# A change to a kernel

A Trainium2 kernel in Tile. Each change is traced through the code before it is run; then its result is given, and at the end why.

## The inputs

From the reference program:

~~~python
kernel_name = 'mk_decoder_postln_d1_seqx_r4_93de76'
~~~

The reference program's inputs, by name, type and shape:

~~~text
x: float32 [8, 256, 512]
ctx_2048: float32 [8, 256, 512]
L0_attn_Wq: float32 [512, 512]
L0_attn_Wk: float32 [512, 512]
L0_attn_Wv: float32 [512, 512]
L0_attn_Wo: float32 [512, 512]
L0_attn_Wdown: float32 [32, 32]
L0_attn_Wup: float32 [32, 32]
L0_xattn_decay: float32 [1, 16, 1]
L0_ffn_gate_cp: float32 [8134]
L0_ffn_up_cp: float32 [8134]
L0_ffn_down_cp: float32 [8134]
~~~

## The kernel

This version passes the check below.

~~~python
from contextlib import ExitStack
import numpy as np
import concourse.bass as bass
import concourse.tile as tile
from concourse import mybir
from concourse.masks import make_identity
from concourse._compat import with_exitstack
F32 = mybir.dt.float32
U32 = mybir.dt.uint32
AF = mybir.ActivationFunctionType
ALU = mybir.AluOpType
AX = mybir.AxisListType
PSUM = bass.MemoryType.PSUM
P = 128
B, T, D = 8, 256, 512
NH, DH = 16, 32
NT = B * T
DC = D // P
INTER = 2048
NCTRL = INTER * D * 10 // 1289
EPS = 1e-5
GT = 512
NG = NT // GT
TC = GT // P
ND = 4
NTILE = INTER // P
NSUM = 8
NSEG = 4
ROT = 244
WIN = 11
STEP, SPAN = 8, 129
RAW = 4 * WIN
K2 = 64
CH = 64
BASE = (
    (0, 0, 0, 0),
    (1, 1, 2, 1),
    (3, 3, 4, 4),
    (5, 5, 6, 6),
    (7, 7, 8, 8),
    (9, 9, 10, 9),
    (12, 11, 12, 11),
    (13, 13, 13, 13),
)
ALONE = (1070, 1135, 1477, 2003, 2025, 2047)
F32_MAX = float(np.finfo(np.float32).max)
def ffn_plan():
    n = INTER * D
    t = np.linspace(0.0, NCTRL - 1.0, n, dtype=np.float64)
    step = (NCTRL - 1.0) / (n - 1.0)
    period = (n - 1.0) / (NCTRL - 1.0)
    piece = np.clip(np.floor(t).astype(np.int64), 0, NCTRL - 2)
    first = (-(float(INTER) * np.arange(D))) % period
    first[first == 0] = period
    order = np.roll(np.argsort(first, kind="stable"), -ROT)
    outs, bounds = [], []
    exact = np.full(INTER, -1)
    for d in range(ND):
        rows = order[d * P : (d + 1) * P]
        lead = first[rows[0]]
        at = first[rows] + np.where(first[rows] < lead - 1e-9, period, 0.0)
        wins = []
        for j in range(-1, 18):
            b = np.clip(np.ceil(at + period * j - 1e-9).astype(int), 0, INTER)
            if b.max() > 0 and b.min() < INTER:
                wins.append((b.min(), b.max()))
                exact[b.min() : b.max()] = d
        outs.append(rows)
        bounds.append(wins)
    copies, perm = [], []
    for d in range(ND):
        todo = sorted(int(h) for h in outs[d])
        runs = []
        for r in range(26):
            m = [h for h in todo if h % 26 == r]
            while m:
                c = 1
                while c < len(m) and m[c] == m[0] + 26 * c:
                    c += 1
                runs.append((m[0], c))
                m = m[c:]
        runs.sort(key=lambda x: (x[1], x[0] // 26, x[0]))
        while runs:
            h0, c = runs.pop(0)
            best = []
            for nxt in [x for x in runs if x[1] == c]:
                dr, chain = nxt[0] - h0, [nxt]
                while (h0 + dr * (len(chain) + 1), c) in runs:
                    chain.append((h0 + dr * (len(chain) + 1), c))
                if len(chain) > len(best):
                    best = chain
            for x in best:
                runs.remove(x)
            dr = best[0][0] - h0 if best else 0
            copies.append((len(perm), h0, len(best) + 1, dr, c))
            for a in range(len(best) + 1):
                perm += [h0 + dr * a + 26 * m for m in range(c)]
        outs[d] = np.array(perm[d * P :])
    kg = piece.reshape(INTER, D)
    knots = [np.flatnonzero(np.diff(kg[i])) + 1 for i in range(INTER)]
    lows = [min(max(STEP * t - 1, 0), SPAN - WIN) for t in range(NTILE)]
    lows = [[a + SPAN * s for s in range(4)] for a in lows]
    may = [[t for t in range(NTILE) if all(any(a <= b <= a + WIN for a in lows[t]) for b in k)] for k in knots]
    segs = []
    for wins in bounds:
        edges = [0] + [x for w in wins for x in w] + [INTER]
        segs.append([(edges[2 * s], edges[2 * s + 1]) for s in range(len(wins) + 1)])
    seg_of = [
        np.array([next(s for s, (a, b) in enumerate(segs[d] + [(0, INTER)]) if a <= i < b) for i in range(INTER)])
        for d in range(ND)
    ]
    def covers(u, d):
        return range(BASE[u][d], BASE[u][d] + NSEG - (u == 0))
    def sums_for(i, d):
        if i in ALONE:
            return [0]
        return [u for u in range(NSUM) if all(e == d or seg_of[e][i] in covers(u, e) for e in range(ND))]
    room = P // ND // NSUM
    held = {(t, d, u): [] for t in range(NTILE) for d in range(ND) for u in range(NSUM)}
    choices = [
        [(t, d, u) for t in may[i] for d in ((exact[i],) if exact[i] >= 0 else range(ND)) for u in sums_for(i, d)]
        for i in range(INTER)
    ]
    def place(i, seen):
        for k in choices[i]:
            if k in seen:
                continue
            seen.add(k)
            if len(held[k]) < room:
                held[k].append(i)
                return True
            for other in list(held[k]):
                if any(k2 not in seen for k2 in choices[other]):
                    held[k].remove(other)
                    if place(other, seen):
                        held[k].append(i)
                        return True
                    held[k].append(other)
        return False
    for i in sorted(range(INTER), key=lambda i: len(choices[i])):
        assert place(i, set())
    def nodes(a, b):
        x = np.arange(a, b, dtype=np.float64)
        if b - a <= 4:
            at = np.concatenate([x, np.full(4 - len(x), float(a))])
            return at, np.eye(max(len(x), 1), 4)[: len(x)]
        at = (a + b - 1) / 2.0 - (b - 1 - a) / 2.0 * np.cos(np.pi * (np.arange(4) + 0.5) / 4)
        f = np.ones((len(x), 4))
        for k in range(4):
            for m in range(4):
                if m != k:
                    f[:, k] *= (x - at[m]) / (at[k] - at[m])
        return at, f
    def taps(sample, k):
        f = sample * step - k
        b = np.stack(
            [
                -0.5 * f + f**2 - 0.5 * f**3,
                1.0 - 2.5 * f**2 + 1.5 * f**3,
                0.5 * f + 2.0 * f**2 - 1.5 * f**3,
                -0.5 * f**2 + 0.5 * f**3,
            ]
        )
        return b, np.stack([np.clip(k + a, 0, NCTRL - 1) for a in (-1, 0, 1, 2)])
    parts = [
        np.array([sorted(held[t, d, u])[m] for d in range(ND) for m in range(room) for u in range(NSUM)])
        for t in range(NTILE)
    ]
    up_b = np.zeros((4, P, INTER // 2))
    up_i = np.zeros((4, P, INTER // 2), np.int64)
    mom = np.zeros((P, DC, 2, 64))
    for t in range(NTILE):
        places = [(np.arange(WIN)[:, None] + np.array(lows[t], dtype=np.float64)).reshape(-1)]
        inside = []
        edges = [0] + [x for a in lows[t] for x in (a, min(a + WIN, D))] + [D]
        for s in range(5):
            a, b = edges[2 * s], edges[2 * s + 1]
            inside.append(min(a, D - 1))
            at = np.full(4, float(inside[-1]))
            if b > a:
                at, f = nodes(a, b)
                for c in (s - 1, s):
                    lo, hi = max(a, c * P), min(b, (c + 1) * P)
                    if 0 <= c < DC and lo < hi:
                        mom[lo - c * P : hi - c * P, c, s - c, t :: NTILE] = f[lo - a : hi - a]
                assert a >= (s - 1) * P and b <= (s + 1) * P
            places.append(at)
        places = np.concatenate(places)
        rows = parts[t][None, :]
        within = np.concatenate([np.minimum(places[:RAW], D - 1).astype(int), np.repeat(inside, 4)])[:, None]
        b, i = taps(rows * D + places[:, None], piece[rows * D + within])
        b = b * (places < D)[None, :, None]
        at = slice(t % 2 * K2, (t % 2 + 1) * K2), slice(t // 2 * P, (t // 2 + 1) * P)
        up_b[:, at[0], at[1]], up_i[:, at[0], at[1]] = b, i
    fact = [[nodes(a, b) if b > a else (np.full(4, float(min(a, INTER - 1))), None) for a, b in s] for s in segs]
    dn_b = np.zeros((4, P, (NTILE + ND) * P))
    dn_i = np.zeros((4, P, (NTILE + ND) * P), np.int64)
    sums = np.zeros((P, NTILE, K2))
    alone = {}
    for t in range(NTILE):
        rows = parts[t]
        for d in range(ND):
            q = slice(d * 32, (d + 1) * 32)
            sample = outs[d][None, :] * INTER + rows[q, None]
            dn_b[:, q, t * P : (t + 1) * P], dn_i[:, q, t * P : (t + 1) * P] = taps(sample, piece[sample])
        for p, i in enumerate(rows):
            u = p % NSUM
            r = t % NSUM + NSUM * (p // NSUM)
            for d in range(ND):
                if d == p // 32:
                    continue
                s = seg_of[d][i]
                if i in ALONE:
                    free = [s for s in range(NSEG) if s not in covers(0, d) or segs[d][s][0] == segs[d][s][1]]
                    taken = alone.setdefault(d, [])
                    taken.append(i)
                    x = free[(len(taken) - 1) // 4] * 4 + (len(taken) - 1) % 4
                    sums[r, t // NSUM * NSUM + u, x * ND + d] = 1.0
                else:
                    x = (s - BASE[u][d]) * 4 + np.arange(4)
                    sums[r, t // NSUM * NSUM + u, x * ND + d] = fact[d][s][1][i - segs[d][s][0]]
    for u in range(NSUM):
        for d in range(ND):
            col = slice((NTILE + d) * P, (NTILE + d + 1) * P)
            for s in range(NSEG):
                a, b = segs[d][BASE[u][d] + s]
                at, inner = fact[d][BASE[u][d] + s][0], np.full(4, min(a, INTER - 1))
                if u == 0 and (s not in covers(0, d) or a == b):
                    at, inner = np.zeros(4), np.zeros(4, np.int64)
                    for k in range(min(4, len(alone[d]))):
                        at[k] = inner[k] = alone[d].pop(0)
                r = ((u % 2 * 16 + s * 4 + np.arange(4)) * 4 + u // 2)[:, None]
                c = np.arange(col.start, col.stop)[None, :]
                inner = piece[outs[d][None, :] * INTER + inner[:, None]]
                dn_b[:, r, c], dn_i[:, r, c] = taps(outs[d][None, :] * INTER + at[:, None], inner)
    assert not any(alone.values())
    return lows, mom, up_b, up_i, dn_b, dn_i, sums, copies, perm
def chunked(*parts):
    return np.ascontiguousarray(np.stack([a.reshape(4, P, -1, CH).transpose(2, 1, 0, 3) for a in parts], 2))
def blocks(a):
    o = np.zeros((P, P), np.float32)
    for j in range(0, P, DH):
        o[j : j + DH, j : j + DH] = a
    return o
class Ordered:
    class Engine:
        def __init__(self, tc, engine):
            self.tc, self.engine = tc, engine
        def __getattr__(self, name):
            f = getattr(self.engine, name)
            return lambda *a, **k: self.tc.keep_in_program_order(f(*a, **k))
    def __init__(self, tc):
        for name in ("tensor", "vector", "scalar", "gpsimd", "sync"):
            setattr(self, name, self.Engine(tc, getattr(tc.nc, name)))
@with_exitstack
def decoder_kernel(ctx: ExitStack, tc: tile.TileContext, x, xT, ctxT, wq, wkT, wvT, woT, wdownT, wup, decay, up_taps, down_taps, mom_f, sum_f, out, plan):
    nc = tc.nc
    scale = 1.0 / float(np.sqrt(DH))
    lows, copies = plan
    const = ctx.enter_context(tc.tile_pool(name="const", bufs=1, side="left"))
    small = ctx.enter_context(tc.tile_pool(name="small", bufs=4, side="left"))
    rows = ctx.enter_context(tc.tile_pool(name="rows", bufs=6, side="left"))
    ps_big = ctx.enter_context(tc.tile_pool(name="ps_big", bufs=4, space=PSUM))
    ps_mm = ctx.enter_context(tc.tile_pool(name="ps_mm", bufs=4, space=PSUM))
    ident = const.tile([P, P], F32, name="ident")
    make_identity(nc, ident)
    neghalf = const.tile([P, 4], F32, name="neghalf")
    nc.gpsimd.memset(neghalf, -0.5)
    x2 = const.tile([P, NT // P, D], F32, name="x2")
    wg = const.tile([P, INTER // 2], F32, name="wg")
    wu = const.tile([P, INTER // 2], F32, name="wu")
    wd = const.tile([P, (NTILE + ND) * P], F32, name="wd")
    done = ExitStack()
    last = done.enter_context(tc.tile_pool(name="last", bufs=1, side="right"))
    mid = ExitStack()
    att = mid.enter_context(tc.tile_pool(name="att", bufs=1, side="right"))
    first = ExitStack()
    early = first.enter_context(tc.tile_pool(name="early", bufs=1, side="right"))
    nc = Ordered(tc)
    units, chains = [], []
    def slot():
        for c in list(chains):
            if next(c, c) is c:
                chains.remove(c)
    def fill(n):
        for i in range(n):
            if units:
                next(units[0][1])
                units[0][2] -= 1
                if not units[0][2]:
                    units.pop(0)
            if i % 2:
                slot()
                some_taps()
    def norm_plain(h, s, o, other=None):
        nm = small.tile([P, 1], F32, tag="nm", name="nm")
        nc.vector.tensor_scalar(nm, s, -1.0 / D, None, ALU.mult)
        yield
        ss = small.tile([P, 1], F32, tag="ss", name="ss")
        nc.scalar.activation(o if other is None else other, h, AF.Square, bias=nm, accum_out=ss)
        yield
        va = small.tile([P, 1], F32, tag="va", name="va")
        nc.gpsimd.tensor_scalar(va, ss, 1.0 / D, EPS, ALU.mult, ALU.add)
        rs = small.tile([P, 1], F32, tag="rs", name="rs")
        nc.gpsimd.tensor_tensor(rs, va, neghalf[:, 0:1], ALU.pow)
        yield
        nc.vector.tensor_scalar(o, h, nm, rs, ALU.add, ALU.mult)
    def norm_wide(h, s, o):
        nm = small.tile([P, 1], F32, tag="nm", name="nm")
        nc.vector.tensor_scalar(nm, s, -1.0 / D, None, ALU.mult)
        mx = small.tile([P, 1], F32, tag="mx", name="mx")
        nc.vector.tensor_reduce(mx, h, AX.X, ALU.max, apply_absolute_value=True)
        yield
        nc.vector.tensor_scalar(mx, mx, 1.0, None, ALU.max)
        c = small.tile([P, 1], F32, tag="c", name="c")
        nc.vector.reciprocal(c, mx)
        nmc = small.tile([P, 1], F32, tag="nmc", name="nmc")
        nc.vector.tensor_tensor(nmc, nm, c, ALU.mult)
        ce = small.tile([P, 1], F32, tag="ce", name="ce")
        nc.vector.tensor_scalar(ce, c, c, EPS, ALU.mult, ALU.mult)
        t = small.tile([P, 1], F32, tag="t", name="t")
        nc.vector.tensor_scalar(t, mx, 2.0**-70, None, ALU.mult)
        yield
        ss = small.tile([P, 1], F32, tag="ss", name="ss")
        nc.scalar.activation(o, h, AF.Square, bias=nmc, scale=c, accum_out=ss)
        yield
        va = small.tile([P, 1], F32, tag="va", name="va")
        nc.vector.tensor_scalar(va, ss, 1.0 / D, ce, ALU.mult, ALU.add)
        rs = small.tile([P, 1], F32, tag="rs", name="rs")
        nc.gpsimd.tensor_tensor(rs, va, neghalf[:, 0:1], ALU.pow)
        tt = small.tile([P, 1], F32, tag="tt", name="tt")
        nc.vector.tensor_scalar(tt, t, t, ss, ALU.mult, ALU.mult)
        ok = small.tile([P, 1], F32, tag="ok", name="ok")
        nc.vector.tensor_scalar(ok, tt, F32_MAX * 2.0**-140, c, ALU.is_le, ALU.mult)
        yield
        rc = small.tile([P, 1], F32, tag="rc", name="rc")
        nc.vector.tensor_tensor(rc, rs, ok, ALU.mult)
        nc.vector.tensor_scalar(o, h, nm, rc, ALU.add, ALU.mult)
    folded, qkvs, rs, sums, xs, yTs = {}, {}, {}, {}, {}, {}
    def taps():
        todo = [(up_taps, s, (wg, wu)) for s in range(INTER // 2 // CH)]
        todo += [(down_taps, s, (wd,)) for s in range(wd.shape[1] // CH)]
        loaded = []
        for at in range(len(todo) + 1):
            if at < len(todo):
                src, s, ws = todo[at]
                c = att.tile([P, 3, 4, CH], F32, tag="taps", name="taps", bufs=2)
                nc.sync.dma_start(out=c[:, : len(ws) + 1], in_=src[s])
                loaded.append(c)
            if at:
                _, s, ws = todo[at - 1]
                c = loaded.pop(0)
                for j, w in enumerate(ws):
                    c4 = c[:, j + 1]
                    nc.gpsimd.tensor_tensor(c4, c4, c[:, 0], ALU.mult)
                    nc.gpsimd.tensor_tensor(c4[:, 0:2, :], c4[:, 0:2, :], c4[:, 2:4, :], ALU.add)
                    nc.gpsimd.tensor_tensor(w[:, s * CH : (s + 1) * CH], c4[:, 0, :], c4[:, 1, :], ALU.add)
            yield
    def some_taps():
        made[0] += 0.62
        while made[0] >= 1:
            made[0] -= 1
            next(weights, None)
    weights, made = taps(), [0]
    def group_tiles(g):
        pool, tag = (att, "odd") if g % 2 else (early, "even")
        return [pool.tile([P, DC, GT], F32, tag=f"{n}_{tag}", name=f"{n}_g") for n in "qkv"]
    def load_x(g):
        xT_g = early.tile([P, DC, GT], F32, tag="xT", name="xT_g")
        nc.sync.dma_start(out=xT_g, in_=xT[:, g * GT : (g + 1) * GT].rearrange("(c p) t -> p c t", p=P))
        return xT_g
    def evict_qkv(g, name, m, ps):
        o = qkvs[g]["qkv".index(name)][:, m, :]
        if name == "q":
            nc.scalar.mul(o, ps, scale)
        elif name == "k":
            nc.vector.tensor_copy(o, ps)
        else:
            nc.scalar.copy(o, ps)
    def project(g, name, m, xT_g):
        ps = ps_mm.tile([P, GT], F32, tag="mm", name=f"ps_{name}")
        for c in range(DC):
            if name == "v":
                lhsT, rhs = xT_g[:, c, m * P : (m + 1) * P], folded[name][:, c, :]
            else:
                lhsT, rhs = folded[name][:, c, m * P : (m + 1) * P], xT_g[:, c, :]
            nc.tensor.matmul(ps, lhsT=lhsT, rhs=rhs, start=(c == 0), stop=(c == DC - 1))
            if c < DC - 1:
                yield
        evict_qkv(g, name, m, ps)
        yield
    def projections(g, xT_g):
        qkvs[g] = group_tiles(g)
        return [[name, project(g, name, m, xT_g), DC] for name in "qkv" for m in range(DC)]
    def recur(n):
        r = last.tile([P, DC, T], F32, tag="r", name="r", bufs=2)
        nc.sync.dma_start(out=r, in_=ctxT[:, n * T : (n + 1) * T].rearrange("(c p) t -> p c t", p=P))
        rs[n] = r
        yield
        yield
        nc.gpsimd.tensor_tensor(r, r, r, ALU.mult)
        yield
        yield
        for ch in range(DC):
            nc.vector.tensor_tensor_scan(
                r[:, ch, :], dec[:, ch : ch + 1].to_broadcast([P, T]), r[:, ch, :], 0.0, ALU.mult, ALU.add
            )
            yield
    def scores(s):
        g, bb, quad = steps[s]
        qT, kT, _ = qkvs[g]
        t0 = bb * T
        sc = [ps_big.tile([P, 2, T], F32, tag="big", name="sc") for _ in range(4)]
        for qc in range(2):
            for j in range(4):
                at = slice(j * DH, (j + 1) * DH)
                nc.tensor.matmul(
                    sc[j][:, qc, :],
                    lhsT=qT[at, quad, t0 + qc * P : t0 + (qc + 1) * P],
                    rhs=kT[at, quad, t0 : t0 + T],
                    start=True,
                    stop=True,
                )
        return sc
    def exponentials(s, j, sc):
        g, bb, quad = steps[s]
        n = g * 2 + bb
        if n not in sums:
            sums[n] = small.tile([P, 2, NH], F32, tag="sums", name="sums")
        h = quad * 4 + j
        nmax = small.tile([P, 2], F32, tag="nmax", name="nmax")
        nc.vector.tensor_reduce(nmax, sc, AX.X, ALU.max, negate=True)
        e = att.tile([P, 2, T], F32, tag="e", name="e", bufs=6)
        for qc in range(2):
            nc.scalar.activation(
                e[:, qc, :], sc[:, qc, :], AF.Exp, bias=nmax[:, qc : qc + 1], accum_out=sums[n][:, qc, h : h + 1]
            )
        return e
    def transposed(e):
        tr = ps_mm.tile([P, 2, T], F32, tag="mm", name="tr_e")
        for kc in range(2):
            for qc in range(2):
                nc.tensor.transpose(tr[:, kc, qc * P : (qc + 1) * P], e[:, qc, kc * P : (kc + 1) * P], ident)
        return tr
    def evicted(tr, copy):
        eT = att.tile([P, 2, T], F32, tag="eT", name="eT", bufs=4)
        copy(eT, tr)
        return eT
    def weighted(s, eTs, av):
        g, bb, quad = steps[s]
        v_g = qkvs[g][2]
        for kc in range(2):
            for j in range(4):
                h = quad * 4 + j
                nc.tensor.matmul(
                    av[j * DH : (j + 1) * DH, quad % 2, :],
                    lhsT=v_g[:, bb * 2 + kc, h * DH : (h + 1) * DH],
                    rhs=eTs[j][:, kc, :],
                    start=(kc == 0),
                    stop=(kc == 1),
                )
    def load_rows(n):
        xs[n] = []
        for qc in range(2):
            x_t = rows.tile([P, D], F32, tag="row", name="x_t")
            r0 = (n * 2 + qc) * P
            nc.sync.dma_start(out=x_t, in_=x[r0 : r0 + P, :])
            xs[n].append(x_t)
    def output(n, qc):
        ps = ps_mm.tile([P, D], F32, tag="mm", name="ps_o")
        for c in range(DC):
            nc.tensor.matmul(
                ps,
                lhsT=yTs[n][c // 2][:, c % 2, qc * P : (qc + 1) * P],
                rhs=w_o[:, c, :],
                start=(c == 0),
                stop=(c == DC - 1),
            )
            if c < DC - 1:
                yield
        h1 = rows.tile([P, D], F32, tag="row", name="h1")
        s1 = small.tile([P, 1], F32, tag="s1", name="s1")
        nc.vector.scalar_tensor_tensor(h1, ps, 1.0, xs[n][qc], ALU.mult, ALU.add, accum_out=s1)
        chains.append(norms(n, qc, h1, s1))
        yield
    def norms(n, qc, h1, s1):
        x1 = rows.tile([P, D], F32, tag="row", name="x1")
        yield from norm_plain(h1, s1, x1)
        tr = ps_mm.tile([P, D], F32, tag="mm", name="tr_r")
        for c in range(DC):
            nc.tensor.transpose(tr[:, c * P : (c + 1) * P], rs[n][:, c, qc * P : (qc + 1) * P], ident)
        yield
        h2 = rows.tile([P, D], F32, tag="row", name="h2")
        s2 = small.tile([P, 1], F32, tag="s2", name="s2")
        nc.vector.scalar_tensor_tensor(h2, tr, 1.0, x1, ALU.add, ALU.mult, accum_out=s2)
        yield from norm_wide(h2, s2, x2[:, n * 2 + qc, :])
    bd_down = early.tile([P, P], F32, name="bd_down")
    bd_up = early.tile([P, P], F32, name="bd_up")
    dec = const.tile([P, DC], F32, name="dec")
    bd_qk = early.tile([P, P], F32, name="bd_qk")
    bd_vo = early.tile([P, P], F32, name="bd_vo")
    w_q = early.tile([P, DC, D], F32, name="w_q")
    w_k = early.tile([P, DC, D], F32, name="w_k")
    w_v = early.tile([P, DC, D], F32, name="w_v")
    w_o = last.tile([P, DC, D], F32, name="w_o")
    folded.update(q=w_q, k=w_k, v=w_v)
    xT_g = early.tile([P, DC, GT], F32, tag="xT", name="xT_g")
    for c in range(DC):
        nc.sync.dma_start(out=w_k[:, c, :], in_=wkT[c * P : (c + 1) * P, :])
        nc.scalar.dma_start(out=xT_g[:, c, :], in_=xT[c * P : (c + 1) * P, 0:GT])
    nc.scalar.dma_start(out=bd_down, in_=wdownT)
    nc.scalar.dma_start(out=bd_up, in_=wup)
    nc.scalar.dma_start(out=dec, in_=decay)
    raw_q = att.tile([P, DC, D], F32, tag="q_odd", name="raw_q")
    nc.sync.dma_start(out=raw_q, in_=wq.rearrange("(c p) i -> p c i", p=P))
    nc.sync.dma_start(out=w_v, in_=wvT.rearrange("(c p) i -> p c i", p=P))
    raw_o = att.tile([P, DC, D], F32, tag="k_odd", name="raw_o")
    nc.sync.dma_start(out=raw_o, in_=woT.rearrange("(c p) i -> p c i", p=P))
    idle = rows.tile([P, D], F32, tag="row", name="idle")
    nc.vector.memset(idle, 1.0)
    ps = ps_mm.tile([P, D], F32, tag="mm", name="ps_idle")
    for n in (D, D, D // 2):
        nc.tensor.matmul(ps[:, :n], lhsT=idle[:, :P], rhs=idle[:, :n], start=True, stop=True)
    NQ = NH // 4
    steps = [(g, bb, quad) for g in range(NG) for bb in range(GT // T) for quad in range(NQ)]
    qkvs[0] = group_tiles(0)
    ks = [ps_big.tile([P, GT], F32, tag="big", name="ps_k0") for _ in range(DC)]
    for c in range(DC):
        for m in range(DC):
            nc.tensor.matmul(
                ks[m], lhsT=w_k[:, c, m * P : (m + 1) * P], rhs=xT_g[:, c, :], start=(c == 0), stop=(c == DC - 1)
            )
    ps = ps_mm.tile([P, 2, P], F32, tag="mm", name="ps_bd")
    nc.tensor.matmul(ps[:, 0, :], lhsT=bd_down, rhs=bd_down, start=True, stop=True)
    nc.tensor.matmul(ps[:, 1, :], lhsT=bd_up, rhs=bd_down, start=True, stop=True)
    nc.vector.tensor_copy(bd_qk, ps[:, 0, :])
    nc.scalar.copy(bd_vo, ps[:, 1, :])
    for m in range(DC):
        evict_qkv(0, "k", m, ks[m])
    for m in range(DC):
        ps = ps_mm.tile([P, D], F32, tag="mm", name="ps_wq")
        for o in range(DC):
            nc.tensor.matmul(
                ps[:, o * P : (o + 1) * P], lhsT=raw_q[:, o, m * P : (m + 1) * P], rhs=bd_qk, start=True, stop=True
            )
        (nc.vector.tensor_copy if m % 2 else nc.scalar.copy)(w_q[:, m, :], ps)
    for name in "qv":
        for m in range(DC):
            for _ in project(0, name, m, xT_g):
                pass
    xT_g = load_x(1)
    chains.append(recur(0))
    sc = scores(0)
    es = [exponentials(0, j, sc[j]) for j in range(4)]
    for m in range(DC):
        ps = ps_mm.tile([P, D], F32, tag="mm", name="ps_wo")
        nc.tensor.matmul(ps, lhsT=bd_vo, rhs=raw_o[:, m, :], start=True, stop=True)
        (nc.vector.tensor_copy if m % 2 else nc.scalar.copy)(w_o[:, m, :], ps)
    slot()
    ffn = {}
    def open_inputs():
        pool = ctx.enter_context(tc.tile_pool(name="inputs", bufs=1, side="left"))
        ffn["pool"] = pool
        ffn["mom"] = mid.enter_context(tc.tile_pool(name="mom", bufs=1, side="right"))
        ffn["dram"] = ctx.enter_context(tc.tile_pool(name="dram", bufs=2, space=bass.MemoryType.DRAM))
        ffn["mf"] = pool.tile([P, DC, 2, K2], F32, name="mf")
        nc.sync.dma_start(out=ffn["mf"], in_=mom_f)
    xgs, reads = {}, []
    def windows(xd, xt, xg):
        past = SPAN * ND - D
        nc.sync.dma_start(out=xd[4 * (SPAN - past) + 3 :: 4, :], in_=xt[:past, 0, :])
        for h, odd, n, j0 in ((0, 0, NTILE // 2 - 1, 1), (1, NTILE - 1, NTILE // 2 - 1, 0)):
            for t, m, j in ((odd, 1, odd // 2), (2 * j0 + h, n, j0)):
                step = 4 * (lows[t + 2][0] - lows[t][0]) if m > 1 else 0
                from_ = bass.AP(xd.tensor, xd.offset + 4 * lows[t][0] * GT, [[GT, RAW], [step * GT, m], [1, GT]])
                nc.sync.dma_start(out=xg[h * K2 : h * K2 + RAW, j : j + m, :], in_=from_)
    def moments(md, xg):
        for h in range(2):
            to = h * K2 + RAW
            from_ = bass.AP(md.tensor, md.offset + h * GT, [[NTILE * GT, 20], [2 * GT, NTILE // 2], [1, GT]])
            nc.sync.dma_start(out=xg[to : to + 20], in_=from_)
    def inputs(b):
        pool, mf = ffn["pool"], ffn["mf"]
        xt = pool.tile([P, DC, GT], F32, tag="x2T", name="x2T")
        xd = ffn["dram"].tile([4 * SPAN, GT], F32, tag="xd", name="xd")
        md = ffn["dram"].tile([1, 20 * NTILE, GT], F32, tag="md", name="md")
        xg = pool.tile([P, NTILE // 2, GT], F32, tag="xg", name="xg", bufs=2)
        xgs[b] = xg
        for c in range(DC):
            tr = ps_mm.tile([P, GT], F32, tag="mm", name="tr_x2")
            for t in range(TC):
                nc.tensor.transpose(tr[:, t * P : (t + 1) * P], x2[:, b * TC + t, c * P : (c + 1) * P], ident)
            (nc.vector.tensor_copy if c % 2 else nc.scalar.copy)(xt[:, c, :], tr)
            nc.gpsimd.dma_start(out=xd[c : 4 * (P - 1 - c) + c + 1 : 4, :], in_=xt[c:, c, :])
            if c:
                row = 4 * (SPAN - c) + c - 1
                nc.sync.dma_start(out=xd[row : row + 4 * c - 3 : 4, :], in_=xt[:c, c, :])
            yield
        if b > 1:
            reads.append(lambda: windows(xd, xt, xg))
        else:
            windows(xd, xt, xg)
        mo = ffn["mom"].tile([P, ND, GT], F32, tag="fin", name="mom")
        ps = {}
        for c in range(DC):
            for s in (c, c + 1):
                if s // 2 not in ps:
                    ps[s // 2] = ps_mm.tile([P, GT], F32, tag="mm", name="ps_mom")
                at = slice(s % 2 * K2, (s % 2 + 1) * K2)
                nc.tensor.matmul(
                    ps[s // 2][at, :],
                    lhsT=mf[:, c, s - c, :],
                    rhs=xt[:, c, :],
                    start=(s == c + 1 or c == 0),
                    stop=(s == c or c == DC - 1),
                )
            if c == 1:
                nc.vector.tensor_copy(mo[:, 0, :], ps[0])
            if c == DC - 1:
                nc.vector.tensor_copy(mo[:, 1, :], ps[1])
                nc.scalar.copy(mo[:K2, 2, :], ps[2][:K2, :])
                nc.gpsimd.dma_start(out=md[:, : 2 * P].rearrange("h (c p) t -> (h p) c t", p=P), in_=mo[:, :2, :])
                nc.gpsimd.dma_start(out=md[0, 2 * P :], in_=mo[:K2, 2, :])
                if b > 1:
                    reads.append(lambda: moments(md, xg))
                else:
                    moments(md, xg)
            yield
    pending = None
    for s, (g, bb, quad) in enumerate(steps):
        n = g * 2 + bb
        if quad == 0 and bb == 0:
            if g + 1 < NG:
                units += projections(g + 1, xT_g)
            else:
                first.close()
                open_inputs()
                units += [["i", inputs(0), 2 * DC], ["i", inputs(1), 2 * DC]]
        if quad == 0 and n:
            load_rows(n - 1)
            o = [["o", output(n - 1, qc), DC] for qc in range(2)]
            if bb and g + 1 < NG:
                units[1:1] = o[:1]
                units.append(o[1])
            else:
                units[1:1] = o
            chains.append(recur(n))
        more = s + 1 < len(steps)
        if more and steps[s + 1][0] != g:
            while any(u[0] != "o" for u in units):
                fill(4)
            if g + 2 < NG:
                xT_g = load_x(g + 2)
        if more:
            sc = scores(s + 1)
        after = []
        def ahead(j):
            if more:
                after.append(exponentials(s + 1, j, sc[j]))
        if quad % 2:
            rec = small.tile([P, 2, 8], F32, tag="rec", name="rec")
            nc.vector.reciprocal(rec, sums[n][:, :, quad // 2 * 8 : quad // 2 * 8 + 8])
            wide = att.tile([P, 2, 8, DH], F32, tag="wide", name="wide")
            nc.vector.tensor_copy(wide, rec.unsqueeze(3).to_broadcast([P, 2, 8, DH]))
        tr0 = transposed(es[0])
        ahead(0)
        eTs = [evicted(tr0, nc.vector.tensor_copy)]
        tr1 = transposed(es[1])
        tr2 = transposed(es[2])
        if pending is not None:
            y, av = pending
            nc.vector.tensor_tensor(y, av, y, ALU.mult)
            pending = None
        eTs.append(evicted(tr1, nc.scalar.copy))
        ahead(1)
        eTs.append(evicted(tr2, nc.vector.tensor_copy))
        fill(2)
        tr3 = transposed(es[3])
        ahead(2)
        eTs.append(evicted(tr3, nc.scalar.copy))
        ahead(3)
        fill(6 if g + 1 < NG else 2)
        if quad % 2:
            tr = ps_mm.tile([P, 2, T], F32, tag="mm", name="tr_rec")
            for q in range(2):
                for qc in range(2):
                    nc.tensor.transpose(
                        tr[:, q, qc * P : (qc + 1) * P],
                        wide[:, qc, q * 4 : q * 4 + 4, :].rearrange("p h r -> p (h r)"),
                        ident,
                    )
            y = last.tile([P, 2, T], F32, tag="yT", name="yT", bufs=4)
            nc.scalar.copy(y, tr)
            yTs.setdefault(n, []).append(y)
        else:
            av = ps_mm.tile([P, 2, T], F32, tag="mm", name="av")
        weighted(s, eTs, av)
        if quad % 2:
            pending = y, av
        es = after
    y, av = pending
    nc.vector.tensor_tensor(y, av, y, ALU.mult)
    nc.scalar.activation(neghalf[:, 3:4], neghalf[:, 2:3], AF.Silu)
    for _ in weights:
        pass
    mid.close()
    load_rows(NG * 2 - 1)
    units += [["o", output(NG * 2 - 1, qc), DC] for qc in range(2)]
    work = ctx.enter_context(tc.tile_pool(name="work", bufs=2, side="left"))
    sf = work.tile([P, NTILE, K2], F32, name="sf", bufs=1)
    nc.sync.dma_start(out=sf, in_=sum_f)
    made[0] = -1e9
    inters, ys, sorted_, xps, nats = {}, {}, {}, {}, {}
    def gate_up(b, j):
        pgs, pus = [], []
        for w, pool, tag, to in ((wg, ps_mm, "mm", pgs), (wu, ps_big, "big", pus)):
            for h in range(2):
                at = slice(h * K2, (h + 1) * K2)
                ps = pool.tile([P, GT], F32, tag=tag, name="pg" if w is wg else "pu")
                nc.tensor.matmul(ps, lhsT=w[at, j * P : (j + 1) * P], rhs=xgs[b][at, j, :], start=True, stop=True)
                to.append(ps)
        for h in range(2):
            sg = work.tile([P, GT], F32, tag="sg", name="sg")
            nc.scalar.activation(sg, pgs[h], AF.Silu)
            inter = work.tile([P, GT], F32, tag="inter", name="inter", bufs=NTILE)
            nc.vector.tensor_tensor(inter, pus[h], sg, ALU.mult)
            inters[b, 2 * j + h] = inter
    def gather(b, t):
        g, r = t // NSUM, t % NSUM
        if not r:
            nats[b, g] = work.tile([P, NSUM, GT], F32, tag=f"nat{g}", name="nat", bufs=1)
        nc.sync.dma_start(out=nats[b, g][r::NSUM], in_=inters[b, t])
    def exact(b, t):
        if t == 0:
            ys[b] = [ps_big.tile([P, GT], F32, tag="big", name=f"y{d}") for d in range(ND)]
        for d in range(ND):
            q = slice(d * 32, (d + 1) * 32)
            nc.tensor.matmul(
                ys[b][d], lhsT=wd[q, t * P : (t + 1) * P], rhs=inters[b, t][q, :], start=(t == 0), stop=False
            )
    def into_sums(b, v):
        if v == 0:
            sorted_[b] = late.tile([P, ND, GT], F32, tag="fin", name="fin")
        acc = ps_mm.tile([P, GT], F32, tag="mm", name="ps_s")
        for g in range(NTILE // NSUM):
            for a in range(2):
                u = 2 * v + a
                nc.tensor.matmul(
                    acc[a * K2 : (a + 1) * K2, :],
                    lhsT=sf[:, g * NSUM + u, :],
                    rhs=nats[b, g][:, u, :],
                    start=(g == 0),
                    stop=(g == NTILE // NSUM - 1),
                )
        o = work.tile([P, GT], F32, tag="inter", name="sum", bufs=NTILE)
        (nc.vector.tensor_copy if v % 2 else nc.scalar.copy)(o, acc)
        nc.gpsimd.dma_start(out=sorted_[b][v::ND], in_=o)
    def finish(b):
        y = late.tile([P, ND, GT], F32, tag="ys", name="ys")
        for d in range(ND):
            nc.tensor.matmul(
                ys[b][d],
                lhsT=wd[:, (NTILE + d) * P : (NTILE + d + 1) * P],
                rhs=sorted_[b][:, d, :],
                start=False,
                stop=True,
            )
            (nc.vector.tensor_copy if d % 2 else nc.scalar.copy)(y[:, d, :], ys[b][d])
        ys[b] = y
    def outcome(b, t):
        tr = ps_mm.tile([P, D], F32, tag="mm", name="tr_y")
        for d in range(ND):
            nc.tensor.transpose(tr[:, d * P : (d + 1) * P], ys[b][:, d, t * P : (t + 1) * P], ident)
        yield
        h3 = rows.tile([P, D], F32, tag="row", name="h3")
        s3 = small.tile([P, 1], F32, tag="s3", name="s3")
        nc.vector.scalar_tensor_tensor(h3, tr, 1.0, xps[b][:, t, :], ALU.mult, ALU.add, accum_out=s3)
        yield from norm_plain(h3, s3, h3, tr)
        r0 = (b * TC + t) * P
        nc.sync.dma_start(out=out[r0 : r0 + P, :], in_=h3)
    def residual(b):
        xp = late.tile([P, TC, D], F32, tag="x2p", name="x2p")
        xps[b] = xp
        i = 0
        for at, h0, n, dr, m in copies:
            for a in range(n):
                nc.gpsimd.tensor_copy(
                    xp[:, :, at + a * m : at + (a + 1) * m],
                    x2[:, b * TC : (b + 1) * TC, h0 + dr * a : h0 + dr * a + 26 * (m - 1) + 1 : 26],
                )
                i += 1
                if i % 6 == 0:
                    yield
    def settle():
        while chains:
            slot()
    for b in range(NG):
        if 0 < b < NG - 1:
            units.append(["i", inputs(b + 1), 2 * DC])
            fill(DC)
        for j in range(NTILE // 2):
            gate_up(b, j)
            gather(b, 2 * j)
            gather(b, 2 * j + 1)
            if b:
                slot()
            if b and j == 2:
                fill(DC)
        if b == 0:
            fill(2 * DC)
        while reads:
            reads.pop(0)()
        for t in range(NTILE):
            exact(b, t)
            if b and t == 0:
                chains += [outcome(b - 1, c) for c in range(TC)]
            slot()
            if b == 0 and t < 5:
                slot()
            if b == 0 and t == 4:
                settle()
                done.close()
                late = ffn["mom"] = ctx.enter_context(tc.tile_pool(name="late", bufs=1, side="right"))
            if t == 7:
                settle()
                chains.append(residual(b))
                for v in range(NSUM // 2):
                    into_sums(b, v)
        assert not units
        finish(b)
    chains += [outcome(NG - 1, t) for t in range(TC)]
    settle()
    mid.close()
def kernel(
    x,
    ctx_2048,
    L0_attn_Wq,
    L0_attn_Wk,
    L0_attn_Wv,
    L0_attn_Wo,
    L0_attn_Wdown,
    L0_attn_Wup,
    L0_xattn_decay,
    L0_ffn_gate_cp,
    L0_ffn_up_cp,
    L0_ffn_down_cp,
):
    import concourse.bacc as bacc
    from concourse.bass_utils import run_bass_kernel_spmd
    x = np.asarray(x).reshape(NT, D)
    lows, mom, up_b, up_i, dn_b, dn_i, sums, copies, perm = ffn_plan()
    pad = np.zeros((4, P, -dn_b.shape[2] % CH))
    dn_b, dn_i = np.concatenate([dn_b, pad], 2), np.concatenate([dn_i, pad.astype(np.int64)], 2)
    ins = {
        "x": x,
        "xT": x.T,
        "ctxT": np.asarray(ctx_2048).reshape(NT, D).T,
        "wq": L0_attn_Wq,
        "wkT": np.asarray(L0_attn_Wk).T,
        "wvT": np.asarray(L0_attn_Wv).T,
        "woT": np.asarray(L0_attn_Wo).T,
        "wdownT": blocks(np.asarray(L0_attn_Wdown).T),
        "wup": blocks(L0_attn_Wup),
        "decay": np.repeat(np.asarray(L0_xattn_decay).reshape(NH), DH).reshape(DC, P).T,
        "up_taps": chunked(up_b.astype(np.float32), np.asarray(L0_ffn_gate_cp)[up_i], np.asarray(L0_ffn_up_cp)[up_i]),
        "down_taps": chunked(dn_b.astype(np.float32), np.asarray(L0_ffn_down_cp)[dn_i]),
        "mom_f": mom.astype(np.float32),
        "sum_f": sums.astype(np.float32),
    }
    nc = bacc.Bacc("TRN2", target_bir_lowering=False, num_devices=1)
    arrays, args = {}, []
    for name, a in ins.items():
        a = np.ascontiguousarray(a)
        arrays[f"in_{name}"] = a
        args.append(nc.dram_tensor(f"in_{name}", a.shape, mybir.dt.from_np(a.dtype), kind="ExternalInput").ap())
    args.append(nc.dram_tensor("out_0", (NT, D), F32, kind="ExternalOutput").ap())
    with tile.TileContext(nc) as tc:
        decoder_kernel(tc, *args, (lows, copies))
    r = run_bass_kernel_spmd(nc, [arrays], core_ids=[0])
    return r.results[0]["out_0"][:, np.argsort(perm)].reshape(B, T, D)
~~~

## The check

Each version is built for the chip and then run in the instruction-level simulator with its race detector on. The run must end, and the outputs must be finite and agree with the reference within bounds. A version can fail by a data race, a semaphore race, a deadlock, NaN or inf, wrong values, a read of memory that it has not written, or a refusal by the build. The simulator fills memory that was never written with NaN and refuses most reads of bytes that still belong to an earlier tile. Tile gives a tile its slot at its first write; tiles of one tag take their slots in the order in which the code first writes them, while other ready work may be reordered; a deadlock over slots is found when the kernel is built.

## Change 1, to the kernel above

~~~diff
--- before.py
+++ after.py
@@ -710,7 +710,7 @@
     sf = work.tile([P, NTILE, K2], F32, name="sf", bufs=1)
     nc.sync.dma_start(out=sf, in_=sum_f)
     made[0] = -1e9
-    inters, ys, sorted_, xps, nats = {}, {}, {}, {}, {}
+    inters, ys, sorted_, xps, nats, late_chains = {}, {}, {}, {}, {}, []
     def gate_up(b, j):
         pgs, pus = [], []
         for w, pool, tag, to in ((wg, ps_mm, "mm", pgs), (wu, ps_big, "big", pus)):
@@ -732,12 +732,18 @@
         nc.sync.dma_start(out=nats[b, g][r::NSUM], in_=inters[b, t])
     def exact(b, t):
         if t == 0:
-            ys[b] = [ps_big.tile([P, GT], F32, tag="big", name=f"y{d}") for d in range(ND)]
-        for d in range(ND):
-            q = slice(d * 32, (d + 1) * 32)
-            nc.tensor.matmul(
-                ys[b][d], lhsT=wd[q, t * P : (t + 1) * P], rhs=inters[b, t][q, :], start=(t == 0), stop=False
-            )
+            ys[b] = [ps_big.tile([P, D], F32, tag="big", name=f"y{c}") for c in range(TC)]
+        for i in range(TC):
+            for d in range(ND):
+                c = (i + d) % TC
+                q = slice(d * 32, (d + 1) * 32)
+                nc.tensor.matmul(
+                    ys[b][c][:, d * P : (d + 1) * P],
+                    lhsT=inters[b, t][q, c * P : (c + 1) * P],
+                    rhs=wd[q, t * P : (t + 1) * P],
+                    start=(t == 0 and i == 0),
+                    stop=False,
+                )
     def into_sums(b, v):
         if v == 0:
             sorted_[b] = late.tile([P, ND, GT], F32, tag="fin", name="fin")
@@ -756,26 +762,25 @@
         (nc.vector.tensor_copy if v % 2 else nc.scalar.copy)(o, acc)
         nc.gpsimd.dma_start(out=sorted_[b][v::ND], in_=o)
     def finish(b):
-        y = late.tile([P, ND, GT], F32, tag="ys", name="ys")
-        for d in range(ND):
-            nc.tensor.matmul(
-                ys[b][d],
-                lhsT=wd[:, (NTILE + d) * P : (NTILE + d + 1) * P],
-                rhs=sorted_[b][:, d, :],
-                start=False,
-                stop=True,
-            )
-            (nc.vector.tensor_copy if d % 2 else nc.scalar.copy)(y[:, d, :], ys[b][d])
-        ys[b] = y
+        for c in range(TC):
+            for d in range(ND):
+                nc.tensor.matmul(
+                    ys[b][c][:, d * P : (d + 1) * P],
+                    lhsT=sorted_[b][:, d, c * P : (c + 1) * P],
+                    rhs=wd[:, (NTILE + d) * P : (NTILE + d + 1) * P],
+                    start=False,
+                    stop=(d == ND - 1),
+                )
+            chain = outcome(b, c)
+            next(chain)
+            late_chains.append(chain)
     def outcome(b, t):
-        tr = ps_mm.tile([P, D], F32, tag="mm", name="tr_y")
-        for d in range(ND):
-            nc.tensor.transpose(tr[:, d * P : (d + 1) * P], ys[b][:, d, t * P : (t + 1) * P], ident)
-        yield
         h3 = rows.tile([P, D], F32, tag="row", name="h3")
         s3 = small.tile([P, 1], F32, tag="s3", name="s3")
-        nc.vector.scalar_tensor_tensor(h3, tr, 1.0, xps[b][:, t, :], ALU.mult, ALU.add, accum_out=s3)
-        yield from norm_plain(h3, s3, h3, tr)
+        nc.vector.scalar_tensor_tensor(h3, ys[b][t], 1.0, xps[b][:, t, :], ALU.mult, ALU.add, accum_out=s3)
+        yield
+        o = work.tile([P, D], F32, tag="o", name="o", bufs=2)
+        yield from norm_plain(h3, s3, h3, o)
         r0 = (b * TC + t) * P
         nc.sync.dma_start(out=out[r0 : r0 + P, :], in_=h3)
     def residual(b):
@@ -812,8 +817,9 @@
             reads.pop(0)()
         for t in range(NTILE):
             exact(b, t)
-            if b and t == 0:
-                chains += [outcome(b - 1, c) for c in range(TC)]
+            if t == 0:
+                chains += late_chains
+                late_chains.clear()
             slot()
             if b == 0 and t < 5:
                 slot()
@@ -828,7 +834,7 @@
                     into_sums(b, v)
         assert not units
         finish(b)
-    chains += [outcome(NG - 1, t) for t in range(TC)]
+    chains += late_chains
     settle()
     mid.close()
 def kernel(
~~~

### Trace

1. The hunks, in order.
- Hunk 1 adds the list `late_chains`.
- Hunk 2, `exact`: `ys[b]` becomes four [128, 512] fp32 tiles of tag "big", one per token chunk `c`. The operands swap, each matmul writes 128 columns, and `start=(t == 0 and i == 0)`.
- Hunk 3, `finish`: 16 matmuls with `sorted_` as `lhsT`. The SBUF tile "ys" is removed and `outcome` is started here. `outcome` loses `tr_y` (tag "mm"), reads `ys[b][t]` from PSUM and gains a scratch tile `o` (pool `work`, bufs=2).
- Hunks 4 and 5 move `late_chains` into `chains` at `t == 0` and after the loop.

2. Do the shapes and the layout agree? In `exact`, `lhsT` is [32, 128 tokens] and `rhs` is [32, 128 outputs], both on partitions `q`. The result is [128 tokens, 128 outputs] in columns `d*128` onward. The removed transposes produced the same layout, `tr[:, d * P : (d + 1) * P]`, so the sum with `xps[b][:, t, :]` lines up. `finish` contracts over 128 partitions on both sides.

3. Does each bank receive exactly one start? A tile is 512 × 4 = 2048 bytes, one bank. The Trainium skill, "PSUM — Partial Sum Buffer", states that a starting matmul clears the written-bits of the whole bank on the quadrants it writes, and that a later matmul overwrites where a bit is clear.
- t=0, i=0: (c,d) = (0,0), (1,1), (2,2), (3,3). Each is a start into a different bank, on all 128 partitions.
- t=0, i=1: (1,0), (2,1), (3,2), (0,3). The bits are clear, so these overwrite.
- i=2 and i=3 fill the remaining blocks. Bank 0 gets d = 0, 3, 2, 1 for i = 0 to 3, each block once.
- t=1 to 15 and `finish` carry no start and accumulate.

The page lists this idiom for groups with disjoint columns, which holds here. The arithmetic is right if the writes land cleanly.

4. Which row tiles write each bank? `q = slice(d * 32, (d + 1) * 32)` puts the operands on partitions 0, 32, 64 or 96, so `d` selects the row tile. In the original, `ys[b][d]` paired bank d with row tile d for all 16 trips. Now the bank follows `c = (i + d) % TC`, and every bank is written by all four row tiles. The issue order for t=0, numbering the matmuls from 0:

| No. | Row tile | Bank |
|---|---|---|
| 0 | 0 | 0 |
| 1 | 1 | 1 |
| 2 | 2 | 2 |
| 3 | 3 | 3 |
| 4 | 0 | 1 |
| 5 | 1 | 2 |
| 6 | 2 | 3 |
| 7 | 3 | 0 |
| 8 | 0 | 2 |

Within one trip of `i` the four banks differ. Across trips, matmul 1 (row tile 1) and matmul 4 (row tile 0) both write bank 1, on all four quadrants, three instructions apart. The pairs 2/5 and 3/6 behave the same way. The last trip of a `t` ends with (c,d) = (3,0), (0,1), (1,2), (2,3). The next `t` opens with row tile 0 on bank 0, three matmuls after row tile 1 wrote it.

5. Does anything keep matmuls 1 and 4 apart? The Trainium skill, "TensorE: Matmul & The Clock Gate", states that matmuls start and end in program order, and also that matmuls on different row groups run concurrently, starting about 4 ns apart. Ordered starts and ordered ends do not exclude overlap. Matmul 4 shares row tile 0 with matmul 0 and may well be held behind it. That delay says nothing about matmul 1, which ends later than matmul 0.

The PSUM page warns that different row tiles cannot use one bank at once, that software must synchronise them, and that disjoint columns of a bank still collide. The two matmuls write columns 128–255 and 0–127, so they have no address dependency. `Ordered` wraps each call in `keep_in_program_order`, which by its name fixes issue order. No printed line makes matmul 4 depend on the completion of matmul 1, and between two TensorE instructions Tile supplies queue order only. This is an unsynchronised bank conflict, first met at b=0, t=0.

6. Does `finish` add a conflict of its own? Its matmuls use the full array. The original also followed 32-row matmuls with a full-array matmul into the same bank. Here the four writes per bank share one tile position and run in order. The DVE read of `ys[b][c]` follows through Tile's dependency, while TensorE moves on to bank c+1, a different tile.

7. Is the new read legal, and is `xps[b]` written before it? `scalar_tensor_tensor(h3, ys[b][t], 1.0, xps[b][:, t, :], ...)` has one PSUM tensor input on VectorE, which is allowed. The read of `xps[b]` moves from block b+1 to `finish(b)`. `residual(b)` joins `chains` at t=7, after that trip's `slot()`. It gets eight advances, t=8 to 15, and yields every 6 copies. It therefore finishes tracing only if there are at most 48 copies. The count comes from `ffn_plan()` and cannot be formed from the printed lines without running it. In the original the readers were traced at t=0 of the next block, after nine further `slot()` calls, or in the final `settle()`. If the count exceeds 48, `finish` reads columns not yet written. This is a second possible fault, later in the run than step 5.

8. Do the slots suffice?
- "big" has 4 slots, all held by `ys[b]`. The reads in `finish(b)` release them before the `pu` tiles of `gate_up(b + 1, 0)`.
- "row" has 6 slots. Four `h3` tiles are live from `finish(b)` until their stores in block b+1. `fill(DC)` there advances `inputs`, which takes no "row" tile. For b=0 the `norms` chains are settled at t=4.
- `s3` uses 4 of 4 slots in `small`.
- `o` has 2 slots for four chains. Each is written once by the Square activation and never read, so it frees at once. `nm`, `ss`, `va` and `rs` have four slots each for the four chains.

No cycle appears.

9. Does the space fit? `work` grows by 2 × 2048 = 4096 bytes per partition, and `late` loses "ys", 4 × 512 × 4 = 8192 bytes. `work` opens while `last` is still open and before `late` exists, so at that point the growth is a net 4 KiB. This is a small growth and a minor risk of refusal.

10. Weighing. The start flags, layouts and slots hold. The row-tile conflict of steps 4 and 5 lies in the instruction stream on every schedule, because the rotation separates banks only within one trip of `i`. It arises in the first `exact` call, ahead of the uncertain `xps` read of step 7. A refusal at build time, for space or for this same hazard, would come earlier but has no printed line to support it. The forecast is a data race, reported as a PSUM bank conflict between matmuls 1 and 4 of `exact(0, 0)`.

Verdict before the run: it fails with a data race (chance of passing: 22 in 100).

### Result

The version failed with a data race.

~~~text
PsumBankConflict: PSUM bank conflict (core 0): PE WRITE(y1_4284) and the earlier PE WRITE(y1_4284) both use PSUM bank 3, partitions 0-31, and nothing orders them: the earlier instruction is PE instruction #1507 and engine PE is only synchronized with PE instructions through #1489. PSUM collision: two Tensor Engine matmuls from different row tiles (stationary operands at SBUF partitions 32 and 0, tiling mode 32x128) write the same PSUM bank quadrant (partitions 0-127 and 0-127) without ordering. The PE array runs different row tiles of one tiling mode concurrently; on trn2 this is NRT error 1004 (PSUM_COLLISION) at 4 or more fp32 columns per matmul and silently wrong sums at 1-2 columns.
Prior Instruction I-4288 :  PE Matmult out=[dt.float32@y1_4284_set+128:[[512, 128], [1, 128]]] in=[dt.float32@wd_80_set+81920:[[2560, 32], [1, 128]], dt.float32@inter_4076_set+16512:[[512, 32], [1, 128]]] start_tensor_calc=True stop_tensor_calc=False tile_size=(32, 128) tile_position=(32, 0) 
Current Instruction I-4291 :  PE Matmult out=[dt.float32@y1_4284_set:[[512, 128], [1, 128]]] in=[dt.float32@wd_80_set:[[2560, 32], [1, 128]], dt.float32@inter_4076_set+128:[[512, 32], [1, 128]]] start_tensor_calc=False stop_tensor_calc=False tile_size=(32, 128) tile_position=(0, 0) 
~~~

## Trying a fix

Steps 4 and 5 found it: matmul 1 is I-4288 (y1 columns from 128, tile_position (32, 0)), and matmul 4 is I-4291 (y1 columns from 0, tile_position (0, 0)). Tying each bank to one row tile removes the pair; step 7's early `xps` read needs `settle()`.

~~~diff
--- before.py
+++ after.py
@@ -733,14 +733,13 @@
     def exact(b, t):
         if t == 0:
-            ys[b] = [ps_big.tile([P, D], F32, tag="big", name=f"y{c}") for c in range(TC)]
-        for i in range(TC):
+            ys[b] = [ps_big.tile([P, GT], F32, tag="big", name=f"y{d}") for d in range(ND)]
+        for c in range(TC):
             for d in range(ND):
-                c = (i + d) % TC
                 q = slice(d * 32, (d + 1) * 32)
                 nc.tensor.matmul(
-                    ys[b][c][:, d * P : (d + 1) * P],
+                    ys[b][d][:, c * P : (c + 1) * P],
                     lhsT=inters[b, t][q, c * P : (c + 1) * P],
                     rhs=wd[q, t * P : (t + 1) * P],
-                    start=(t == 0 and i == 0),
+                    start=(t == 0 and c == 0),
                     stop=False,
                 )
@@ -766,10 +765,11 @@
             for d in range(ND):
                 nc.tensor.matmul(
-                    ys[b][c][:, d * P : (d + 1) * P],
+                    ys[b][d][:, c * P : (c + 1) * P],
                     lhsT=sorted_[b][:, d, c * P : (c + 1) * P],
                     rhs=wd[:, (NTILE + d) * P : (NTILE + d + 1) * P],
                     start=False,
-                    stop=(d == ND - 1),
+                    stop=(c == TC - 1),
                 )
+        for c in range(TC):
             chain = outcome(b, c)
             next(chain)
@@ -778,5 +778,8 @@
         h3 = rows.tile([P, D], F32, tag="row", name="h3")
         s3 = small.tile([P, 1], F32, tag="s3", name="s3")
-        nc.vector.scalar_tensor_tensor(h3, ys[b][t], 1.0, xps[b][:, t, :], ALU.mult, ALU.add, accum_out=s3)
+        for d in range(ND):
+            at = slice(d * P, (d + 1) * P)
+            nc.vector.tensor_tensor(h3[:, at], ys[b][d][:, t * P : (t + 1) * P], xps[b][:, t, at], ALU.add)
+        nc.vector.tensor_reduce(s3, h3, AX.X, ALU.add)
         yield
         o = work.tile([P, D], F32, tag="o", name="o", bufs=2)
@@ -834,4 +837,5 @@
                     into_sums(b, v)
         assert not units
+        settle()
         finish(b)
     chains += late_chains
~~~

Bank d now receives only row tile d in `exact`, with one start at t=0, c=0; token blocks keep disjoint columns. `finish` ends all 16 matmuls before any read, and `settle()` traces every residual copy first. Tiles and space are unchanged, and the build already passed. Remaining risks are the changed summation order, the four-bank reads that each `h3` needs, and a hidden slot fault; all look small. Chance of passing: 87 in 100.

The patched version passed the check.

The run confirms that the patched version passes, though it was not run on a chip. It cures the fault: each bank of `exact` receives one row tile, still token-major and without `tr_y`. It gives up the one-read `h3` with `accum_out`, and the overlap of reading one chunk while `finish` computes the next. "Needs `settle()`" is not proven: no run tested that line alone, or counted the copies.

## Why change 1 failed

The Trainium skill, "PSUM — Partial Sum Buffer", gives the rule that decides the case: different row tiles must not write one bank and quadrant at once, and software must synchronise them. Queue order alone does not. The original kernel was protected by `ys[b][d]`, one bank per row tile.

With 128 fp32 columns per matmul, an overlap on a chip would raise error 1004 according to both page and message (not run on a chip).

The trace in hindsight. Steps 4 and 5 decided it.

- Step 4, "both write bank 1": 1 is the tile index, while the message gives the physical bank as 3.
- Step 7, "traced at t=0 of the next block, after nine further `slot()` calls": `fill(DC)` also calls `slot()` twice. That gives 12 calls before t=0 in blocks 1 and 2 and 10 in block 3. The `xps` read is traced at t=1, after the first `yield`.

Step 5 judged the unprinted `keep_in_program_order` "by its name"; the message confirms that nothing orders the pair. The doubt about a build refusal in steps 9 and 10 is settled, since the kernel built. The copy count of step 7 stays open: the patched version traces all copies before `finish(b)`, whatever their number.

To carry over. When a change remaps the outputs of matmuls whose operands sit on slices of the partitions, such as 32 or 64 rows, list (row tile, PSUM bank, quadrants) for each matmul across loop trips, not only within one trip. Check that no quadrant of a bank is written from two row tiles of one tiling mode without a completion wait, even at disjoint columns.
